# A change to a kernel

A Trainium2 kernel in raw Bass. Each change is traced through the code before it is run; then its result is given, and at the end why.

## The inputs

From the reference program:

~~~python
kernel_name = 'mk_vit_tower_d2_tok_img768_r4_1eecf5'
~~~

The reference program's inputs, by name, type and shape:

~~~text
x: float32 [64, 3, 96, 96]
L0_tok_g1: float32 [36, 768]
L0_tok_W: float32 [192, 768]
L0_tok_b: float32 [192]
L0_tok_g2: float32 [36, 192]
L0_attn_w_qkv: float32 [192, 576]
L0_attn_b_qkv: float32 [576]
L0_attn_scale: float32 [12]
L0_attn_w_proj: float32 [192, 192]
L0_attn_b_proj: float32 [192]
L0_ffn_Wqk: float32 [192, 384]
L0_ffn_bqk: float32 [384]
L0_ffn_Wv: float32 [3, 192, 64]
L0_ffn_bv: float32 [3, 64]
L0_ffn_conv_w: float32 [64, 1, 3]
L0_ffn_conv_b: float32 [64]
L0_ffn_glob: float32 [4, 64]
L0_ffn_pos_bias: float32 [64, 64]
L0_ffn_Wg1: float32 [192, 32]
L0_ffn_bg1: float32 [32]
L0_ffn_Wg2: float32 [32, 3]
L0_ffn_bg2: float32 [3]
L0_ffn_Wp: float32 [192, 192]
L0_ffn_bp: float32 [192]
L1_attn_Wq: float32 [192, 192]
L1_attn_bq: float32 [192]
L1_attn_Wk: float32 [192, 192]
L1_attn_bk: float32 [192]
L1_attn_Wv: float32 [192, 192]
L1_attn_bv: float32 [192]
L1_attn_rel_table: float32 [255, 192]
L1_attn_Wpk: float32 [192, 192]
L1_attn_bpk: float32 [192]
L1_attn_Wpq: float32 [192, 192]
L1_attn_bpq: float32 [192]
L1_attn_Wo: float32 [192, 192]
L1_attn_bo: float32 [192]
L1_ffn_gate_w: float32 [192, 4]
L1_ffn_gate_b: float32 [4]
L1_ffn_gate_center: float32 [4]
L1_ffn_w1: float32 [4, 192, 768]
L1_ffn_b1: float32 [4, 768]
L1_ffn_w2: float32 [4, 768, 192]
L1_ffn_b2: float32 [4, 192]
~~~

## The kernel

This version passes the check below. Parts that the changes do not touch are left out, as marked.

~~~python
from contextlib import ExitStack
import numpy as np
import concourse.bass as bass
from concourse import mybir
F32 = mybir.dt.float32
U32 = mybir.dt.uint32
BF16 = mybir.dt.bfloat16
ALU = mybir.AluOpType
ACT = mybir.ActivationFunctionType
AX = mybir.AxisListType.X
B, CH, IMG, PS = 64, 3, 96, 16
NTOK = (IMG // PS) ** 2
# ... lines 13 to 15 left out
HC = C // 2
H, D = 12, 16
GI = 3
TT = GI * NTOK
NT = 2 * -(-B // (2 * GI))
BP = NT * GI
NP = NT // 2
# ... lines 23 to 25 left out
NE, HID = 4, 768
# ... lines 27 to 39 left out
SLABS = ["o0", "fq", "fk", "fv", "q1", "k1", "v1", "o1", "pk", "pq"]
# ... lines 41 to 43 left out
W_PACK += [(n, 2 * C) for n in SLABS] + [
    ("fg1", 2 * GH), ("fg2", E0), ("fpa", C), ("fpb", C), ("gate", 2 * NE), ("center", NE),
    ("relT", 2 * REL), ("relrevT", 2 * REL), ("rank_up", E0),
    ("rank_down", NE), ("conv", 4), ("b2", NE * C),
    ("before", TT), ("id_high", NT), ("id_low", NT), ("tile_at", NM), ("row_no", TM)]
# ... lines 49 to 66 left out
def build(nc, x_in, tok_in, w_in, moe_in, rel2, rel3, xn_rows, h_rows, out):
    ctx = ExitStack()
    with ctx:
        def sb(name, shape, dtype=F32):
            return ctx.enter_context(nc.sbuf_tensor(name, shape, dtype))
        names = """tok_first tok_consts w_first w_consts w_late side_tables moe_weights load_x0 load_x1 xg_ready ssq_ready tok_ps
# ... lines 73 to 76 left out
            h0 h1 h2 h3 q_ps k_ps v_ps v_copied v_saved v_loaded vblk_ready qz_ready kblk_ready s_ps biased biased2
            row_max centred exped row_sum pn_ready pt_ps pT_ready o_ps oT_ready y_ps
# ... lines 79 to 81 left out
            gwsum f_w_step f_w_ready f_inv l1_q_ps l1_k_ps l1_q_stored l1_k_stored xnT_saved load_xnT
            relT_ps rel_ps rel_dve rel_high rel_act rel_out load_rel
            gate_ps choice_step onehot xn_stored h_stored
# ... lines 85 to 87 left out
        sem = {n: ctx.enter_context(nc.semaphore(n)) for n in names}
# ... lines 89 to 97 left out
        def slab(name):
            return w(name).rearrange("p (c n) -> p c n", c=2)
# ... lines 100 to 114 left out
        xnT_b = sb("xnT_b", [HC + 1, 2, 2, TT])
# ... lines 116 to 207 left out
        id_sum = view(q_flat, sort_at, 128, NM)
        id_hole = view(q_flat, sort_at, 128, NM)
        mx = view(k_flat, moe_at, 128, 2, C)
        mh = view(k_flat, moe_at, 128, 2, C)
        my = view(k_flat, moe_at, 128, 2, C)
        mxT = view(k_flat, moe_at, HC + 1, 2, 2, TM)
        w1_now = tail[0:HC + 1, 0:2 * 2 * HID].rearrange("p (u c n) -> p u c n", u=2, c=2)
        tail_at[0] = 2 * 2 * HID
        hidT = view(tail, tail_at, 128, 2, HID)
        ps = ctx.enter_context(nc.psum_tensor("ps", [128, 8, 512], F32))
        def bk(n):
            return ps[:, n, :]
        def bank(u, n):
            return ps[:, 4 * u + n, :]
        def c1(u, n, rows=TT):
            return col[0:rows, u, n:n + 1]
        wt = tokw("wt").rearrange("p (k n) -> p k n", k=KF)
        ident = tokw("ident")
        load_x = [sem["load_x0"], sem["load_x1"]]
        got_x, got_h, put = ([sem["%s%d" % (n, u)] for u in range(2)] for n in ("got_x", "got_h", "put"))
        KINDS = (0, 1, 2, 4)
        GATE, GATE_P = 17, 6
        stats, mean, rstd_in, rstd, xn_s, xnT_ps, xnT_s = (
            {k: sem["%s%d" % (n, k)] for k in KINDS}
            for n in ("stats", "mean", "rstd_in", "rstd", "xn", "xnT_ps", "xnT"))
# ... lines 233 to 239 stand in the diff
        low_terms_at = rel_flat[0:NT * TT * 8 * NTOK].rearrange("(m x) -> m x", x=8 * NTOK)
        high_terms_at = rel_flat[NT * TT * 8 * NTOK:NT * TT * 12 * NTOK].rearrange("(m x) -> m x", x=4 * NTOK)
        saved = rel3.rearrange("(p t) r x -> p (t r x)", t=2)[:, 0:HC * 2 * 2 * TT].rearrange("p (q x) -> p q x", q=HC)
        v_at = HC * 2 * 2 * TT
        v_saved_at = rel3.rearrange("(p t) r x -> p (t r x)", t=2)[:, v_at:v_at + TT * 2 * C]\
            .rearrange("p (t c) -> p t c", t=TT)
        def tiles_of(i):
            return bass.ds(i * 2, 2)
        def pair_cols(n):
            return col[0:TT, :, n:n + 1]
        block = ctx.enter_context(nc.Block())
        def plain(eng):
            eng.nop(nofuse=True)
        @block.sync
        def _(sp):
            sp.dma_start(x_sb[:, 0, :], x_in[0]).then_inc(load_x[0], 16)
            sp.dma_start(tokc[:, 0:TOK_FIRST], tok_in[:, 0:TOK_FIRST]).then_inc(sem["tok_first"], 16)
            sp.dma_start(x_sb[:, 1, :], x_in[1]).then_inc(load_x[1], 16)
            sp.dma_start(tokc[:, TOK_FIRST:TOK_USED], tok_in[:, TOK_FIRST:TOK_USED]).then_inc(sem["tok_consts"], 16)
            at_mask, at_scale = W_AT["head_mask"][0], W_AT["head_scale"][0]
            for u in range(2):
                rows = slice(64 * u, 64 * u + 64)
                sp.dma_start(head_cols[rows, :], w_in[0:64, at_mask:at_mask + 6]).then_inc(sem["side_tables"], 16)
                sp.dma_start(scale_cols[rows, 1, :], w_in[32:96, at_scale:at_scale + 2])\
                    .then_inc(sem["side_tables"], 16)
# ... lines 265 to 267 left out
            def load_pixels(i, u):
                before = (i - 1) * 2 + u
                sp.wait_ge(sem["xg_ready"], before + 1)
                plain(sp)
                sp.wait_ge(sem["ssq_ready"], GI * (before + 1))
                plain(sp)
                sp.dma_start(x_sb[:, u, :], x_in[i * 2 + u]).then_inc(load_x[u], 16)
            def store_v(i, s):
                sp.wait_ge(sem["v_copied"], s * NP + i + 1)
                plain(sp)
                sp.dma_start(v_saved_at[i], v_rows[s]).then_inc(sem["v_saved"], 16)
            def load_v(i, s, first=False):
                sp.wait_ge(sem["v_saved"], 16 * (s * NP + i + 1))
                if not first:
                    plain(sp)
                    sp.wait_ge(sem["vblk_ready"], s * NP + i)
                plain(sp)
                sp.dma_start(v_sides[s].rearrange("p (b x) -> p b x", b=GI),
                             v_saved_at[i].rearrange("(b j) c -> j b c", b=GI)).then_inc(sem["v_loaded"], 16)
            def save_norm(i):
                sp.wait_ge(xnT_s[2], i + 1)
                plain(sp)
# ... lines 290 to 297 left out
            with sp.Fori(4, NP) as i:
# ... lines 299 to 324 left out
            def load_norm(i, first=False):
                if not first:
                    sp.wait_ge(sem["v_ps"], NP + i)
                    plain(sp)
                sp.dma_start(xnT_a[0:HC].rearrange("p u c t -> p (u c t)"), saved[i]).then_inc(sem["load_xnT"], 16)
            def load_terms(i, first=False):
                if not first:
                    sp.wait_ge(sem["biased2"], i)
                    plain(sp)
# ... lines 334 to 341 left out
            def store_rows(i):
                sp.wait_ge(sem["h3"], i + 1)
                plain(sp)
# ... lines 345 to 347 left out
                plain(sp)
                sp.dma_start(xn_rows.rearrange("(t p) c -> p t c", p=TT)[:, tiles_of(i), :], xn_b[:])\
                    .then_inc(sem["xn_stored"], 16)
# ... lines 351 to 361 left out
            with sp.Fori(3, NP - 1) as i:
# ... lines 363 to 377 left out
        def _(pe):
            def project_tokens(dst, lhs, weights):
                for c in range(2):
                    rows = HC + c
                    last = nc.tensor.matmul(dst, lhs[0:rows, c, :], weights[0:rows, c, :],
                                            start=(c == 0), stop=(c == 1))
                return last
# ... lines 385 to 403 left out
            def project_heads(q, k, q_bank, k_bank, both, q_done, k_done):
                project_wide(bk(q_bank)[:, 0:2 * TT], slab(q), 0, 128, both)
                project_wide(bk(k_bank)[:, 0:2 * TT], slab(k), 0, 128, both)
                project_halves(bk(q_bank)[:, 2 * TT:3 * TT], slab(q), both).then_inc(q_done, 1)
                project_halves(bk(k_bank)[:, 2 * TT:3 * TT], slab(k), both).then_inc(k_done, 1)
            def project_head(name, n, both, done):
                project_wide(bk(n)[:, 0:2 * TT], slab(name), 0, 128, both)
                project_halves(bk(n)[:, 2 * TT:3 * TT], slab(name), both).then_inc(done, 1)
# ... lines 412 to 428 left out
            def transpose_norm(k, i, n=None):
                pe.wait_ge(xn_s[k], i * 2 + 2)
                for u in range(2):
                    for c in range(2):
                        at = (2 * u + c) * TT
                        last = nc.tensor.transpose(bk(norm_bank[k] if n is None else n)[0:HC, at:at + TT],
                                                   norm_out[k][:, u, c * HC:(c + 1) * HC], ident[0:TT, 0:TT])
                last.then_inc(xnT_ps[k], 1)
            def front_v(weights, n, sides=(0, 1)):
                for u in sides:
                    last = project_tokens(bk(n)[0:TT, u * C:(u + 1) * C], xnT_a[:, u], weights)
                last.then_inc(sem["v_ps"], 1) if 1 in sides else None
            def scores(at):
                pe.wait_ge(sem["qz_ready"], at + 1)
                pe.wait_ge(sem["kblk_ready"], at + 1)
                for m in range(3):
                    for b in range(GI):
                        i0, j0 = b * TT, b * NTOK
                        for s in range(2):
                            rows = slice(64 * s, 64 * s + 64)
                            q, k = (qz2, kblk2) if m == 2 else (qz[:, m], kblk[:, m])
                            dst = bk(4 + s)[0:TT, m * 144:(m + 1) * 144].rearrange("p (h j) -> p h j", h=4)
                            last = nc.tensor.matmul(dst, q[rows, i0:i0 + TT], k[rows, :, j0:j0 + NTOK],
                                                    start=(b == 0), stop=(b == GI - 1))
                last.then_inc(sem["s_ps"], 1)
            def turn(at, banks):
                pe.wait_ge(sem["pn_ready"], at + 1)
                for n in range(12):
                    u, k = n // 6, n % 6
                    group = k // 2 * 6 + u * 2 + k % 2 if k < 4 else u * 6 + k
                    last = nc.tensor.transpose(bk(banks[n // 4])[0:SLOT, n % 4 * TT:(n % 4 + 1) * TT],
                                               pp[:, group * 128:group * 128 + SLOT], ident[0:TT, 0:TT])
                    if n % 4 == 3:
                        last.then_inc(sem["pt_ps"], 1)
            def values(at, n):
                for u in range(2):
                    pe.wait_ge(sem["pT_ready"], 3 * at + 2 + u)
                    for b in range(GI):
                        for c in range(2):
                            for r in range(3):
                                p = 3 * c + r
                                i0 = (2 * u + c) * TT + b * NTOK
                                last = nc.tensor.matmul(bk(n)[32 * r:32 * r + 32, i0:i0 + NTOK],
                                                        vblk[0:SLOT, (b * 2 + u) * 6 + p, :],
                                                        pTa[:, 6 * u + p, b * NTOK:(b + 1) * NTOK],
                                                        start=True, stop=True)
                last.then_inc(sem["o_ps"], 1)
            def project_out(at, weights, n):
                pe.wait_ge(sem["oT_ready"], at + 1)
                for u in range(2):
                    last = project_tokens(bk(n)[0:TT, u * C:(u + 1) * C], oT[:, u], weights)
                last.then_inc(sem["y_ps"], 1)
            def ffn_project(i, logits=None):
                pe.wait_ge(xnT_s[1], i + 1)
                project_wide(bk(7)[0:GH, 0:2 * TT], slab("fg1"), 0, GH, xnT_b).then_inc(sem["f_g1_ps"], 1)
                for n, name in enumerate(("fq", "fk")):
                    project_halves(bk(2 + n)[:, 2 * TT:3 * TT], slab(name), xnT_b)
                if logits is not None:
                    ffn_logits(i, logits)
                project_wide(bk(2)[:, 0:2 * TT], slab("fq"), 0, 128, xnT_b).then_inc(sem["f_q_ps"], 1)
                project_wide(bk(3)[:, 0:2 * TT], slab("fk"), 0, 128, xnT_b).then_inc(sem["f_qk_ps"], 1)
            def ffn_gate_v(i, n=None):
                pe.wait_ge(sem["f_g1_ready"], i + 1)
                for u in range(2):
                    project_tokens(bk(7)[0:TT, u * C:(u + 1) * C], xnT_b[:, u], slab("fv"))
# ... lines 494 to 505 left out
            def ffn_v(i):
                for u in range(2):
                    last = project_tokens(bk(7)[0:TT, u * C:(u + 1) * C], xnT_b[:, u], slab("fv"))
# ... lines 509 to 542 left out
            def keep_clock(n, count):
                for _ in range(count):
                    nc.tensor.matmul(bk(n)[:, 0:432], ident, tokw("wt")[:, 0:432], start=True, stop=True)
            def step(n, a, b, c, first=False):
                if b is not None:
# ... lines 548 to 550 left out
                    else:
                        keep_clock(7, 2)
                    turn(b, TURN0)
# ... lines 554 to 557 left out
                if b is not None:
                    pe.wait_ge(sem["vblk_ready"], b + 1)
                    values(b, 3)
                if a is not None:
                    transpose_norm(0, a)
                    if b is None:
                        keep_clock(3, 1)
                if b is not None:
                    if c is not None and not first:
                        pe.wait_ge(sem["l1_q_stored"], c)
                    project_out(b, slab("o0"), 4)
                if a is not None:
                    pe.wait_ge(xnT_s[0], a + 1)
                    project_heads("q0", "k0", 6, 7, xnT_a, sem["q_ps"], sem["k_ps"])
                    front_v(slab("v0"), V0)
# ... lines 573 to 583 left out
                elif n is not None:
# ... lines 585 to 596 left out
                if a is not None:
                    if b is not None and c is None:
                        pe.wait_ge(sem["h1"], b + 1)
                    scores(a)
# ... lines 601 to 604 left out
                if a is not None and b is None:
                    keep_clock(7, 3)
                if b is not None:
                    if a is not None:
                        pe.wait_ge(sem["v_copied"], a + 1)
# ... lines 610 to 616 left out
                if c is not None and n is not None:
                    pe.wait_ge(xnT_s[2], c + 1)
# ... lines 619 to 621 left out
            def finish(b, c, d):
# ... lines 623 to 625 left out
                turn(b, TURN_LAST)
                ffn_scores(c)
                pe.wait_ge(sem["vblk_ready"], b + 1)
                values(b, 3)
                transpose_norm(2, d)
                project_out(b, slab("o0"), 2)
                pe.wait_ge(sem["biased"], b + 1)
                pe.wait_ge(xnT_s[2], d + 1)
                project_heads("q1", "k1", 4, 5, xnT_c, sem["l1_q_ps"], sem["l1_k_ps"])
                keep_clock(3, 1)
                pe.wait_ge(sem["f_v_copied"], c + 1)
                transpose_norm(1, b)
                keep_clock(3, 1)
# ... lines 639 to 647 left out
                for n, (name, table) in enumerate((("pk", "relrevT"), ("pq", "relT"))):
                    at = 2 * n * REL
                    project_features(bk(2)[0:128, at:at + REL], slab(name), 0, 128, slab(table))
                    for u in range(2):
                        last = project_features(bk(2)[64 * u:64 * u + 64, at + REL:at + 2 * REL], slab(name), 128, 64,
                                                slab(table))
                last.then_inc(sem["relT_ps"], 1)
                keep_clock(3, 2)
                ffn_turn(b, 0)
                keep_clock(3, 1)
# ... lines 658 to 661 left out
                pe.wait_ge(xnT_s[2], c + 1)
# ... lines 663 to 665 left out
                keep_clock(3, 2)
                transpose_norm(2, b)
                keep_clock(3, 1)
                pe.wait_ge(xnT_s[2], b + 1)
# ... lines 670 to 680 left out
            keep_clock(7, 3)
# ... lines 682 to 687 left out
            with pe.Fori(1, NP - 3) as i:
# ... lines 689 to 711 left out
                                                tokens[rows, j::NTOK], table[rows, 1, :, at:at + NTOK],
                                                start=True, stop=True)
                last.then_inc(sem["rel_ps"], 1)
            for g in range(6):
                if g == 1:
                    pe.wait_ge(sem["l1_q_stored"], NP)
                if g >= 2:
                    pe.wait_ge(sem["rel_dve"], g - 1)
                    pe.wait_ge(sem["rel_act"], g - 1)
                low_terms(4 * (g % 2), k_flat, pq_pairs, g)
            pe.wait_ge(sem["rel_dve"], 5)
            pe.wait_ge(sem["rel_act"], 5)
            for g in range(6):
                if g >= 2:
                    pe.wait_ge(sem["rel_act"], 6 + g - 1)
                    pe.wait_ge(sem["rel_high"], g - 1)
                high_terms(2 * (g % 2), kT_high, pq_pairs, g)
            pe.wait_ge(sem["rel_act"], 6)
            for g in range(6):
                if g == 1:
                    pe.wait_ge(sem["rel_act"], 12)
                    pe.wait_ge(sem["rel_high"], 6)
                pe.wait_ge(sem["rel_dve"], 6 + max(0, g - 1))
                low_terms(4 * ((g + 1) % 2), q_flat, pk_pairs, g)
            for g in range(6):
# ... lines 737 to 796 stand in the diff
            pe.wait_ge(sem["prefix_ready"], 4)
            nc.tensor.matmul(bk(2)[0:cells, 0:TT], oh_all, ones[0:TT, 0:TT], start=True, stop=True)\
                .then_inc(sem["count_ps"], 1)
            nc.tensor.matmul(bk(0)[0:TT, 0:cells], w("before")[0:TT, :], oh_all, start=True, stop=False)
            pe.wait_ge(sem["count_ready"], 1)
            nc.tensor.matmul(bk(0)[0:TT, 0:cells], count_rows, prefix[:, 0:cells], start=False, stop=True)
            nc.tensor.matmul(bk(3)[0:TT, 0:NE], count_rows, prefix[:, cells:cells + NE], start=True, stop=True)\
                .then_inc(sem["rank_ps"], 1)
            for t in range(NT):
                if t % NP == 0:
                    pe.wait_ge(sem["perm_ready"], 3 + t // NP)
                last = nc.tensor.matmul(bank(0, 2)[:, 0:2 * NM], perm[:, t, :],
                                        tile_id[:, t].rearrange("p d m -> p (d m)"),
                                        start=(t == 0), stop=(t == NT - 1))
            last.then_inc(sem["ids_ps"], 1)
            def expert_of(k):
                return pe.value_load(tile_expert[0:1, bass.ds(k, 1)], min_val=0, max_val=NE - 1)
            def turn_x(p, u):
                k = p * 2 + u
                pe.wait_ge(got_x[u], (p + 1) * 16)
                for c in range(2):
                    last = nc.tensor.transpose(bank(u, 2)[0:HC, c * TM:(c + 1) * TM],
                                               mx[:, u, c * HC:(c + 1) * HC], ident)
                last.then_inc(sem["x_turned_ps"], 1)
            def hidden(p, u):
# ... lines 822 to 851 left out
            keep_clock(7, 5)
            turn_x(0, 0)
            keep_clock(7, 0)
            turn_x(0, 1)
            keep_clock(7, 0)
# ... lines 857 to 859 left out
            with pe.Fori(1, NP - 2) as i:
# ... lines 861 to 869 left out
        def _(dve):
            V = nc.vector
            def norm_stats(k, i):
                c0 = norm_at[k]
                for u in range(2):
                    plain(dve)
                    V.bn_stats(col[0:TT, u, c0:c0 + 6], hres[:, i * 2 + u, :]).then_inc(stats[k], 1)
                for u in range(2):
                    dve.wait_ge(stats[k], i * 2 + u + 1)
                    plain(dve)
                    V.bn_aggr(col[0:TT, u, c0 + 8:c0 + 10], col[0:TT, u, c0:c0 + 6]).then_inc(mean[k], 1)
            def norm_apply(k, i):
                c0 = norm_at[k]
                dve.wait_ge(rstd[k], i + 1)
                for u in range(2):
                    plain(dve)
                    V.tensor_scalar(norm_out[k][:, u, :], hres[:, i * 2 + u, :], c1(u, c0 + 8), c1(u, c0 + 12),
                                    ALU.subtract, ALU.mult).then_inc(xn_s[k], 1)
            def residual(i, src_ps, src_at, n, h_sem):
                dve.wait_ge(src_ps, src_at + 1)
                plain(dve)
# ... lines 891 to 906 left out
            def probabilities(at, n=None):
                p3 = pr_a[:].rearrange("p (g j) -> p g j", j=NTOK)
                dve.wait_ge(sem["exped"], at + 1)
                V.tensor_reduce(row_sum, p3, AX, ALU.add).then_inc(sem["row_sum"], 1)
                dve.wait_ge(sem["row_sum"], 2 * at + 1)
                V.reciprocal(row_sum, row_sum).then_inc(sem["row_sum"], 1)
                if n is not None:
                    embed_norm(n)
                dve.wait_ge(sem["row_sum"], 2 * at + 2)
                V.tensor_tensor(pp[:].rearrange("p (g x) -> p g x", x=64)[:, :, 0:NTOK], p3,
                                row_sum.unsqueeze(2).broadcast_to([TT, 2 * H, NTOK]), ALU.mult)\
                    .then_inc(sem["pn_ready"], 1)
            V.memset(f_q0[:], 0.0)
            V.memset(xnT_a[HC:HC + 1], 1.0)
            V.memset(xnT_b[HC:HC + 1], 1.0)
# ... lines 922 to 946 left out
            def embed_out(i):
                dve.wait_ge(sem["rms2"], i + 1)
                for u in range(2):
                    plain(dve)
# ... lines 951 to 1031 left out
            def step(n, a, b, c, first=False):
# ... lines 1033 to 1036 left out
                if a is not None:
                    norm_apply(0, a)
# ... lines 1039 to 1049 left out
                if b is not None:
                    if c is not None and not first:
                        dve.wait_ge(xnT_ps[2], c)
                    norm_apply(1, b)
# ... lines 1054 to 1061 left out
                if n is None:
                    ffn_gate_hidden(b)
                    residual(c, sem["f_y_ps"], c, 6, sem["h2"])
                    probabilities(a)
# ... lines 1066 to 1068 left out
                    dve.wait_ge(xnT_ps[1], b + 1)
                    norm_apply(2, c)
# ... lines 1071 to 1077 left out
                if c is not None:
                    if b is not None:
                        dve.wait_ge(xnT_ps[1], b + 1)
                    norm_apply(2, c)
                if n is not None:
                    embed_scale(n, 1)
                if a is not None:
                    probabilities(a, n)
# ... lines 1086 to 1089 left out
            def finish(b, c, d):
# ... lines 1091 to 1093 left out
                dve.wait_ge(xnT_ps[2], d + 1)
                norm_apply(1, b)
# ... lines 1096 to 1102 left out
                dve.wait_ge(xnT_ps[1], b + 1)
                norm_apply(2, c)
# ... lines 1105 to 1111 left out
                dve.wait_ge(xnT_ps[2], b)
                norm_apply(2, b)
# ... lines 1114 to 1129 left out
            with dve.Fori(1, NP - 3) as i:
# ... lines 1131 to 1146 left out
            dve.wait_ge(sem["rel_act"], 6)
            dve.wait_ge(sem["rel_dve"], 6)
            for g in range(6):
                n = 4 * ((g + 1) % 2)
                low = rel_low[:, g * GROUP:(g + 1) * GROUP].rearrange("p i r x -> p r i x")
                dve.wait_ge(sem["rel_ps"], 12 + g + 1)
                V.tensor_tensor(low, ps[0:BP, n:n + 4, 0:GROUP * 72].rearrange("p r (i x) -> p r i x", i=GROUP), low,
                                ALU.add).then_inc(sem["rel_dve"], 1)
            dve.wait_ge(sem["rel_act"], 12)
            dve.wait_ge(sem["rel_high"], 6)
            for g in range(6):
                n = 4 * ((g + 1) % 2)
                high = rel_high[:, g * GROUP:(g + 1) * GROUP].rearrange("p i q x -> p q i x")
                dve.wait_ge(sem["rel_ps"], 18 + g + 1)
                V.tensor_tensor(high, ps[0:97, n:n + 2, 0:GROUP * 72].rearrange("p q (i x) -> p q i x", i=GROUP), high,
                                ALU.add).then_inc(sem["rel_dve"], 1)
            def bias_scores(i):
                dve.wait_ge(sem["s_ps"], NP + i + 1)
                dve.wait_ge(sem["load_rel"], (i + 1) * 32)
                scored = ps[0:TT, 4:6, 0:H * NTOK].rearrange("p s (m x) -> p s m x", m=3)
                V.tensor_tensor(by_side[:, :, 0:2], scored[:, :, 0:2],
                                rel_t[:, :, 0:288].rearrange("p u (s x) -> p s u x", s=2), ALU.add)
                V.tensor_tensor(by_side[:, :, 2], scored[:, :, 2], rel_t[:, :, 288:432], ALU.add)\
                    .then_inc(sem["biased2"], 1)
                centre(NP + i, sem["biased2"], i + 1)
            def gate_scores(i):
# ... lines 1173 to 1179 stand in the diff
                same_expert = prefix[:, cells:cells + NE]
                in_use = w("third_mask")[0:TT, 0:1]
                V.tensor_reduce(same_expert, ident[0:cells, 0:cells].rearrange("p (t e) -> p e t", e=NE), AX, ALU.add)\
                    .then_inc(sem["prefix_ready"], 1)
                for digit in ("id_high", "id_low"):
                    last_tile = w(digit)[0:TT, NT - 1:NT]
                    V.tensor_scalar(last_tile, last_tile, in_use, None, ALU.mult).then_inc(sem["prefix_ready"], 1)
                dve.wait_ge(sem["prefix_ready"], 1)
                V.tensor_tensor(prefix[:, 0:cells].rearrange("p (t e) -> p t e", e=NE),
                                w("before")[0:cells, 0:cells].rearrange("p (t e) -> p t e", e=NE),
                                same_expert.unsqueeze(1).broadcast_to([cells, NT, NE]), ALU.mult)\
                    .then_inc(sem["prefix_ready"], 1)
            def choose_experts():
                def over_experts(n):
                    return peak[:, n, :].unsqueeze(2).broadcast_to([TT, NT, NE])
                dve.wait_ge(sem["choice_step"], NP)
                V.tensor_reduce(peak[:, 0, :], logits, AX, ALU.max).then_inc(sem["choice_step"], 1)
                dve.wait_ge(sem["choice_step"], NP + 1)
                V.tensor_tensor(best, logits, over_experts(0), ALU.is_ge).then_inc(sem["choice_step"], 1)
                dve.wait_ge(sem["choice_step"], NP + 2)
                V.tensor_tensor(best, best, w("rank_down")[0:TT, :].unsqueeze(1).broadcast_to([TT, NT, NE]),
                                ALU.mult).then_inc(sem["choice_step"], 1)
                dve.wait_ge(sem["choice_step"], NP + 3)
                V.tensor_reduce(peak[:, 1, :], best, AX, ALU.max).then_inc(sem["choice_step"], 1)
                dve.wait_ge(sem["choice_step"], NP + 4)
                V.tensor_tensor(oh[:], best, over_experts(1), ALU.is_equal).then_inc(sem["choice_step"], 1)
# ... lines 1206 to 1237 stand in the diff
            def sort_op(instruction):
                steps[0] += 1
                instruction.then_inc(sem["sort_step"], 1)
                dve.wait_ge(sem["sort_step"], steps[0])
            def by_expert(flat):
                return flat.rearrange("p (t e) -> p e t", e=NE)
            place3 = place.rearrange("p (e t) -> p e t", e=NE)
            tile_at = w("tile_at")[0:TT, :]
            dve.wait_ge(sem["count_ps"], 1)
            V.tensor_copy(count_rows, bk(2)[0:cells, 0:TT]).then_inc(sem["count_ready"], 1)
            sort_op(V.memset(e_start[:, 0:1], 0.0))
            dve.wait_ge(sem["rank_ps"], 1)
            sort_op(V.tensor_scalar(e_tiles, bk(3)[0:TT, 0:NE], ROUND_UP, ROUND_BIG, ALU.add, ALU.add))
            sort_op(V.tensor_scalar(e_start[:, 1:NE], e_tiles[:, 0:NE - 1], ROUND_BIG, None, ALU.subtract))
            for e in range(2, NE):
                sort_op(V.tensor_tensor(e_start[:, e:e + 1], e_start[:, e - 1:e], e_start[:, e:e + 1], ALU.add))
            sort_op(V.tensor_tensor(place3, e_start.unsqueeze(2).broadcast_to([TT, NE, NT]),
                                    by_expert(bk(0)[0:TT, 0:cells]), ALU.add))
            sort_op(V.tensor_tensor(place3, place3, oh.rearrange("p t e -> p e t"), ALU.mult))
            sort_op(V.tensor_reduce(spot, place.rearrange("p (e t) -> p t e", e=NE), AX, ALU.add))
            sort_op(V.tensor_scalar(tile_start, spot, -ROUND_UP, ROUND_BIG, ALU.add, ALU.add))
            sort_op(V.tensor_scalar(tile_start, tile_start, ROUND_BIG, None, ALU.subtract))
            V.tensor_tensor(spot_in, spot, tile_start, ALU.subtract).then_inc(sem["spot_ready"], 1)
            sort_op(V.tensor_tensor(in_tile, tile_start.unsqueeze(2).broadcast_to([TT, NT, NM]),
                                    tile_at.unsqueeze(1).broadcast_to([TT, NT, NM]), ALU.is_equal))
# ... lines 1263 to 1325 left out
            with dve.Fori(1, NP - 2) as i:
# ... lines 1327 to 1334 left out
        def _(act):
            A = nc.scalar
            def copy_norm(k, i, n=None):
                act.wait_ge(xnT_ps[k], i + 1)
                A.activation(norm_outT[k][0:HC], bk(norm_bank[k] if n is None else n)[0:HC, 0:4 * TT]
                             .rearrange("p (u c t) -> p u c t", u=2, c=2), ACT.Copy).then_inc(xnT_s[k], 1)
            def copy_v(at, n, s, first=False):
# ... lines 1342 to 1344 left out
                A.activation(v_rows[s], bk(n)[0:TT, 0:2 * C], ACT.Copy).then_inc(sem["v_copied"], 1)
            def spread_v(at, s):
                act.wait_ge(sem["v_loaded"], 16 * (at + 1))
                for h in range(2):
                    cols = slice(16 * h, 16 * h + 16)
                    last = A.activation(vblk[64 * h:64 * h + NTOK, :, cols],
                                        v_sides[s].rearrange("p (g x) -> p g x", x=2 * D)[:, :, cols], ACT.Copy)
                last.then_inc(sem["vblk_ready"], 1)
# ... lines 1353 to 1355 left out
            def exponentials(at, scale):
                act.wait_ge(sem["centred"], at + 1)
                A.activation(pr_a[:], sc_a[:], ACT.Exp, scale=scale).then_inc(sem["exped"], 1)
            def copy_turned(at, n, banks):
                act.wait_ge(sem["pt_ps"], 3 * at + n + 1)
                A.activation(pTa[:, 4 * n:4 * n + 4, :],
                             bk(banks[n])[0:SLOT, 0:4 * TT].rearrange("p (k t) -> p k t", k=4), ACT.Copy)\
                    .then_inc(sem["pT_ready"], 1)
            def copy_values(at, n):
                act.wait_ge(sem["o_ps"], at + 1)
                A.activation(oT[0:HC], bk(n)[0:HC, 0:4 * TT].rearrange("p (u c t) -> p u c t", u=2, c=2), ACT.Copy)\
                    .then_inc(sem["oT_ready"], 1)
# ... lines 1368 to 1415 left out
            def ffn_copy_values(i):
                act.wait_ge(sem["f_o_ps"], i + 1)
                values = bk(6)[:, 0:4 * TT].rearrange("p (u c t) -> p u c t", u=2, c=2)
                A.activation(f_oT[0:HD0], values[0:HD0], ACT.Copy)
                A.activation(f_oT[HD0:128, :, 0, :], values[HD0:128, :, 0, :], ACT.Copy).then_inc(sem["f_oT"], 1)
            keep_q = (qT_low, qT_high, 4, "l1_q_ps", "l1_q_stored")
            keep_k = (kT_low, kT_high, 5, "l1_k_ps", "l1_k_stored")
            def keep_qk(i, sides=(keep_q, keep_k)):
                for low, high, n, done, stored in sides:
                    act.wait_ge(sem[done], i + 1)
                    plain(act)
# ... lines 1427 to 1430 left out
            def step(n, a, b, c, first=False):
                if b is not None:
                    for m in range(3):
                        copy_turned(b, m, TURN0)
                if c is not None:
                    gate_exp2(c)
                if b is not None:
                    copy_values(b, 3)
                if a is not None:
                    copy_norm(0, a)
# ... lines 1441 to 1453 left out
                if b is not None:
                    copy_norm(1, b)
                if n is not None:
                    square_embedded(n, 0)
                if a is not None:
                    exponentials(a, 1.0)
                    spread_v(a, 0)
# ... lines 1461 to 1467 left out
                if c is not None:
                    if not first:
                        act.wait_ge(sem["xnT_saved"], c * 16)
                    copy_norm(2, c)
# ... lines 1472 to 1485 left out
            def finish(b, c, d):
                for m in range(3):
                    copy_turned(b, m, TURN_LAST)
                gate_exp(c)
                copy_values(b, 3)
                act.wait_ge(sem["xnT_saved"], d * 16)
                copy_norm(2, d)
# ... lines 1493 to 1495 left out
                copy_norm(1, b)
# ... lines 1497 to 1506 left out
                copy_norm(2, c, 7)
# ... lines 1508 to 1510 left out
                copy_norm(2, b)
# ... lines 1512 to 1524 left out
            step(2, 1, 0, None)
            step(3, 2, 1, 0, first=True)
            with act.Fori(1, NP - 3) as i:
                step(i + 3, i + 2, i + 1, i)
            step(None, NP - 1, NP - 2, NP - 3)
            finish(NP - 1, NP - 2, NP - 3)
            keys_low = rel_low.rearrange("p i r (h j) -> p r i h j", h=2)
            keys_high = rel_high.rearrange("p i q (h j) -> p q i h j", h=2)
            for g in range(6):
                act.wait_ge(sem["rel_ps"], g + 1)
                for r in range(2, 4):
                    last = A.activation(keys_low[:, r, :, :, g * GROUP:(g + 1) * GROUP],
                                        bk(4 * (g % 2) + r)[0:BP, 0:GROUP * 72].rearrange("p (j h i) -> p i h j", j=GROUP, h=2),
                                        ACT.Copy)
                last.then_inc(sem["rel_act"], 1)
            for g in range(6):
                n = 2 * (g % 2)
                act.wait_ge(sem["rel_ps"], 6 + g + 1)
                A.activation(keys_high[:, 0, :, :, g * GROUP:(g + 1) * GROUP],
                             bk(n)[0:97, 0:GROUP * 72].rearrange("p (j h i) -> p i h j", j=GROUP, h=2),
                             ACT.Copy).then_inc(sem["rel_act"], 1)
            def spread_q1(i):
                act.wait_ge(sem["s_ps"], NP + i)
                plain(act)
                part = bass.ds(i * TT, TT)
                A.activation(diagonal(qz[:]), qT_low[:, :, part].rearrange("p u (b n) -> p u b n", b=GI), ACT.Copy)
# ... lines 1551 to 1582 stand in the diff
                    act.wait_ge(sem["moe_ps"], k - 1)
                for half in range(2):
                    act.wait_ge(sem["hid_ps"], 2 * k + 1 + half)
                    A.activation(hidT[:, u, half * 3 * TM:(half + 1) * 3 * TM], bank(u, half)[:, 0:3 * TM],
                                 ACT.Gelu).then_inc(sem["hid_ready"], 1)
            activate(0, 0, True)
            activate(0, 1, True)
            with act.Fori(1, NP - 1) as i:
                for u in range(2):
                    activate(i, u)
            activate(NP - 1, 0)
        @block.gpsimd
        def _(pool):
            G = nc.gpsimd
            def power(k, i):
                c0 = norm_at[k]
                pool.wait_ge(mean[k], i * 2 + 2)
                plain(pool)
                G.tensor_scalar(pair_cols(c0 + 11), pair_cols(c0 + 9), LN_EPS, None, ALU.add).then_inc(rstd_in[k], 1)
                pool.wait_ge(rstd_in[k], i + 1)
                G.tensor_tensor(pair_cols(c0 + 12), pair_cols(c0 + 11), mhalf[0:TT].unsqueeze(2), ALU.pow)\
                    .then_inc(rstd[k], 1)
            def pixel_power(i, u):
                pool.wait_ge(sem["rms1_in"], i * 2 + u + 1)
                G.tensor_tensor(c1(u, 1), c1(u, 0), mhalf[0:TT, 0:1], ALU.pow).then_inc(sem["rms1"], 1)
            def embed_power(i):
# ... lines 1609 to 1613 left out
            def gate_logits(i):
                at = i * GATE
                for u in range(2):
                    pool.wait_ge(sem["f_logits"], i + 1)
                    plain(pool)
# ... lines 1619 to 1636 left out
            def gate_shares(i):
# ... lines 1638 to 1640 left out
                for u in range(2):
                    plain(pool)
                    G.tensor_scalar(gs[:, u, 21:22], gs[:, u, 24:25], gs[:, u, 25:26], gs[:, u, 26:27],
                                    ALU.min, ALU.min).then_inc(sem["gate_step"], 1)
                for u in range(2):
                    pool.wait_ge(sem["gate_step"], at + 5 + u)
                    plain(pool)
# ... lines 1648 to 1652 left out
                for u in range(2):
                    plain(pool)
                    G.tensor_scalar(gs[:, u, 45:46], gs[:, u, 28:29], gs[:, u, 29:30], gs[:, u, 30:31],
                                    ALU.max, ALU.max).then_inc(sem["gate_step"], 1)
                for u in range(2):
                    pool.wait_ge(sem["gate_step"], at + 10 + u)
                    plain(pool)
# ... lines 1660 to 1679 left out
            def step(n, a, b, c, first=False):
                if c is not None:
                    gate_weights(c, a)
                elif a is not None:
# ... lines 1684 to 1725 left out
            with pool.Fori(1, NP - 3) as i:
# ... lines 1727 to 1729 left out
            def spread_k1(i):
                pool.wait_ge(sem["s_ps"], NP + i)
                plain(pool)
# ... lines 1733 to 1735 left out
                plain(pool)
# ... lines 1737 to 1745 left out
            with pool.Fori(1, NP - 3) as i:
# ... lines 1747 to 1772 left out
            pool.wait_ge(sem["xn_stored"], 16 * NP)
# ... lines 1774 to 1798 left out
def layout(a):
# ... lines 1800 to 1819 left out
    slabs = {
# ... lines 1821 to 1826 left out
        "v1": (a["L1_attn_Wv"], a["L1_attn_bv"]), "o1": (a["L1_attn_Wo"], a["L1_attn_bo"]),
        "pk": (a["L1_attn_Wpk"], a["L1_attn_bpk"]), "pq": (a["L1_attn_Wpq"], a["L1_attn_bpq"]),
        "gate": (a["L1_ffn_gate_w"], a["L1_ffn_gate_b"]),
# ... lines 1830 to 1841 left out
    _put(wp, W_AT, "head_mask", (np.arange(HC)[:, None] // D == head).astype(np.float32))
    _put(wp, W_AT, "head_scale", np.repeat(a["L0_attn_scale"], D).reshape(2, HC).T)
# ... lines 1844 to 1876 left out
~~~

## The check

Each version is built for the chip and then run in the instruction-level simulator with its race detector on. The run must end, and the outputs must be finite and agree with the reference within bounds. A version can fail by a data race, a semaphore race, a deadlock, NaN or inf, wrong values, a read of memory that it has not written, or a refusal by the build. The simulator fills memory that was never written with NaN and refuses most reads of bytes that still belong to an earlier tile.

## Change 1, to the kernel above

~~~diff
--- before.py
+++ after.py
@@ -233,7 +233,7 @@
         norm_at = {0: 16, 1: 64, 2: 64, 4: 64}
         norm_out = {0: xn_a, 1: xn_b, 2: xn_b, 4: xn_b}
         norm_outT = {0: xnT_a, 1: xnT_b, 2: xnT_c, 4: xnT_b}
-        norm_bank = {0: 2, 1: 7, 2: 6, 4: 6}
+        norm_bank = {0: 2, 1: 7, 2: 6, 4: 3}
         V0, V1 = 2, 2
         TURN0, TURN_LAST, TURN1, TURN1_LAST = (6, 7, 2), (6, 5, 2), (0, 1, 6), (0, 4, 6)
         rel_flat = rel2.rearrange("t p x -> (t p x)")
@@ -737,60 +737,74 @@
                 pe.wait_ge(sem["rel_dve"], 6 + 5 + g)
                 high_terms(4 * ((g + 1) % 2), qT_high, pk_pairs, g)
             pe.wait_ge(sem["rel_dve"], 18)
-            def step1(a, b, c, n=None, idle=0):
-                if a is not None:
-                    if b is not None:
-                        pe.wait_ge(sem["biased2"], a)
-                    scores(NP + a)
-                    keep_clock(1, idle)
-                if b is not None:
-                    if c is not None:
-                        pe.wait_ge(xnT_s[4], c)
-                    if a is None:
-                        pe.wait_ge(sem["biased2"], NP)
-                    elif c is not None:
-                        pe.wait_ge(sem["choice_step"], c)
-                    turn(NP + b, TURN1 if a is not None else TURN1_LAST)
-                    if a is None:
-                        keep_clock(2, 1)
+            def gate_product(d):
+                pe.wait_ge(xnT_s[4], d + 1)
+                for u in range(2):
+                    last = project_tokens(bk(3)[0:TT, 4 * TT + u * NE:4 * TT + (u + 1) * NE], xnT_b[:, u], slab("gate"))
+                last.then_inc(sem["gate_ps"], 1)
+            def step1(a, b, d, n=None, idle=0, first=False, follows=True):
+                if b is not None:
+                    pe.wait_ge(sem["biased2"], a)
+                scores(NP + a)
+                keep_clock(3, idle)
+                if d is not None:
+                    if not first:
+                        pe.wait_ge(sem["choice_step"], d)
+                    transpose_norm(4, d)
+                if b is not None:
+                    turn(NP + b, TURN1)
+                if d is not None:
+                    gate_product(d)
                 if n is not None:
                     pe.wait_ge(sem["load_xnT"], n * 16 + 16)
                     pe.wait_ge(sem["v_copied"], NP + n)
                     front_v(slab("v1"), V1, (0,))
-                elif a is not None:
-                    keep_clock(3, 1)
+                elif b is not None:
+                    pe.wait_ge(sem["v_copied"], 2 * NP)
+                    keep_clock(V1, 1)
                 if b is not None:
                     pe.wait_ge(sem["vblk_ready"], NP + b + 1)
                     pe.wait_ge(sem["pT_ready"], 3 * (NP + b) + 3)
                     values(NP + b, 0)
                 if n is not None:
                     front_v(slab("v1"), V1, (1,))
-                if c is not None and b is not None:
-                    transpose_norm(4, c)
-                if c is not None:
-                    pe.wait_ge(sem["h3"], c + 1)
-                    pe.wait_ge(sem["choice_step"], c)
-                if b is not None:
+                if b is not None:
+                    if follows:
+                        pe.wait_ge(sem["h3"], b)
                     project_out(NP + b, slab("o1"), 7)
-                if c is not None:
-                    if b is None:
-                        keep_clock(2, 3)
-                        transpose_norm(4, c)
-                        keep_clock(2, 1)
-                    pe.wait_ge(xnT_s[4], c + 1)
-                    for u in range(2):
-                        last = project_tokens(bk(1)[0:TT, u * NE:(u + 1) * NE], xnT_b[:, u], slab("gate"))
-                    last.then_inc(sem["gate_ps"], 1)
+            def last_steps(b):
+                pe.wait_ge(sem["choice_step"], b - 2)
+                transpose_norm(4, b - 2)
+                gate_product(b - 2)
+                pe.wait_ge(sem["biased2"], NP)
+                turn(NP + b, TURN1_LAST)
+                keep_clock(V1, 1)
+                pe.wait_ge(sem["pT_ready"], 3 * (NP + b) + 3)
+                pe.wait_ge(sem["vblk_ready"], NP + b + 1)
+                values(NP + b, 0)
+                pe.wait_ge(sem["choice_step"], b - 1)
+                transpose_norm(4, b - 1)
+                pe.wait_ge(sem["h3"], b)
+                project_out(NP + b, slab("o1"), 7)
+                gate_product(b - 1)
+                keep_clock(V1, 3)
+                pe.wait_ge(sem["choice_step"], b)
+                transpose_norm(4, b)
+                keep_clock(V1, 1)
+                gate_product(b)
+            step1(0, None, None)
             pe.wait_ge(sem["load_xnT"], 16)
             front_v(slab("v1"), V1)
-            step1(0, None, None, 1)
-            step1(1, 0, None, 2, 4)
-            step1(2, 1, 0, 3)
-            with pe.Fori(1, NP - 3) as i:
-                step1(i + 2, i + 1, i, i + 3)
-            step1(NP - 1, NP - 2, NP - 3)
-            step1(None, NP - 1, NP - 2)
-            step1(None, None, NP - 1)
+            pe.wait_ge(sem["load_xnT"], 32)
+            pe.wait_ge(sem["v_copied"], NP + 1)
+            front_v(slab("v1"), V1)
+            step1(1, 0, None, 2, 2, follows=False)
+            step1(2, 1, None, 3)
+            step1(3, 2, 0, 4, first=True)
+            with pe.Fori(1, NP - 4) as i:
+                step1(i + 3, i + 2, i, i + 4)
+            step1(NP - 1, NP - 2, NP - 4)
+            last_steps(NP - 1)
             pe.wait_ge(sem["onehot"], 1)
             pe.wait_ge(sem["fills_ready"], 2)
             oh_all = oh.rearrange("p t e -> p (t e)")
@@ -1173,7 +1187,7 @@
                 dve.wait_ge(sem["gate_ps"], i + 1)
                 plain(dve)
                 V.tensor_tensor(logits[:, tiles_of(i), :],
-                                bk(1)[0:TT, 0:2 * NE].rearrange("p (u e) -> p u e", u=2),
+                                bk(3)[0:TT, 4 * TT:4 * TT + 2 * NE].rearrange("p (u e) -> p u e", u=2),
                                 w("center")[0:TT, :].unsqueeze(1).broadcast_to([TT, 2, NE]), ALU.subtract)\
                     .then_inc(sem["choice_step"], 1)
             def make_prefix():
@@ -1206,32 +1220,33 @@
                 dve.wait_ge(sem["choice_step"], NP + 5)
                 V.tensor_scalar(oh[:, NT - 1, :], oh[:, NT - 1, :], w("third_mask")[0:TT, 0:1], None, ALU.mult)\
                     .then_inc(sem["onehot"], 1)
-            def step1(a, b, c, first=False):
-                if a is not None:
-                    bias_scores(a)
+            def norm_next(c):
+                dve.wait_ge(sem["xn_stored"], c * 16)
+                plain(dve)
+                dve.wait_ge(xnT_ps[4], c)
+                plain(dve)
+                norm_apply(4, c)
+            def step1(a, b, c, d, first=False):
+                bias_scores(a)
                 if c is not None:
-                    if not first:
-                        dve.wait_ge(sem["xn_stored"], c * 16)
-                        plain(dve)
-                    norm_apply(4, c)
-                if a is not None:
-                    probabilities(NP + a)
+                    norm_apply(4, c) if first else norm_next(c)
+                if d is not None:
+                    gate_scores(d)
+                probabilities(NP + a)
                 if b is not None:
                     add_residual(b, sem["y_ps"], NP + b, 7, sem["h3"], 4)
-                if c is not None:
-                    gate_scores(c)
             make_prefix()
-            step1(0, None, None)
-            step1(1, 0, None)
-            step1(2, 1, 0, first=True)
-            with dve.Fori(1, NP - 2) as i:
-                step1(i + 2, i + 1, i)
-            dve.wait_ge(sem["xn_stored"], (NP - 2) * 16)
-            norm_apply(4, NP - 2)
+            step1(0, None, None, None)
+            step1(1, 0, None, None)
+            step1(2, 1, 0, None, first=True)
+            step1(3, 2, 1, 0)
+            with dve.Fori(1, NP - 3) as i:
+                step1(i + 3, i + 2, i + 1, i)
+            gate_scores(NP - 3)
+            norm_next(NP - 2)
             add_residual(NP - 1, sem["y_ps"], 2 * NP - 1, 7, sem["h3"], 4)
             gate_scores(NP - 2)
-            dve.wait_ge(sem["xn_stored"], (NP - 1) * 16)
-            norm_apply(4, NP - 1)
+            norm_next(NP - 1)
             gate_scores(NP - 1)
             choose_experts()
             steps = [0]
@@ -1551,32 +1566,37 @@
                 plain(act)
                 A.activation(q2_diagonal, qT_high[:, part].rearrange("p (b n) -> p b n", b=GI), ACT.Copy)\
                     .then_inc(sem["qz_ready"], 1)
-            def step1(n, a, b, c):
+            def step1(n, a, b, d):
+                if d is not None:
+                    copy_norm(4, d)
                 if b is not None:
                     for m in range(3):
-                        copy_turned(NP + b, m, TURN1 if a is not None else TURN1_LAST)
+                        copy_turned(NP + b, m, TURN1)
                 if n is not None:
                     spread_q1(n)
                 if b is not None:
                     copy_values(NP + b, 0)
-                if a is not None:
-                    exponentials(NP + a, 1.0 / (3.0 * D) ** 0.5)
-                if c is not None:
-                    copy_norm(4, c)
+                exponentials(NP + a, 1.0 / (3.0 * D) ** 0.5)
                 if n is not None:
                     copy_v(NP + n, V1, 1)
-                if a is not None:
-                    spread_v(NP + a, 1)
+                spread_v(NP + a, 1)
+            def last_steps(b):
+                copy_norm(4, b - 2)
+                for m in range(3):
+                    copy_turned(NP + b, m, TURN1_LAST)
+                copy_values(NP + b, 0)
+                copy_norm(4, b - 1)
+                copy_norm(4, b)
             spread_q1(0)
             copy_v(NP, V1, 1)
             step1(1, 0, None, None)
             step1(2, 1, 0, None)
-            step1(3, 2, 1, 0)
-            with act.Fori(1, NP - 3) as i:
-                step1(i + 3, i + 2, i + 1, i)
-            step1(None, NP - 1, NP - 2, NP - 3)
-            step1(None, None, NP - 1, NP - 2)
-            step1(None, None, None, NP - 1)
+            step1(3, 2, 1, None)
+            step1(4, 3, 2, 0)
+            with act.Fori(1, NP - 4) as i:
+                step1(i + 4, i + 3, i + 2, i)
+            step1(None, NP - 1, NP - 2, NP - 4)
+            last_steps(NP - 1)
             def activate(p, u, first=False):
                 k = p * 2 + u
                 if not first:
~~~

### Trace

1. Hunks in order.
- `norm_bank[4]` moves from bank 6 to bank 3.
- PE: gate product split out, written to bank 3 columns 4*TT onward. `step1` carries `d`, three pairs behind `a`. The second `front_v` moves out of `step1(0, ...)`. `last_steps` is new. Banks 0, 1, 2, 3, 6, 7 and 4/5 are touched.
- DVE `gate_scores` reads bank 3 instead of bank 1.
- DVE `step1` takes `d`. `norm_next` waits on `xn_stored` and `xnT_ps[4]`. The gate read precedes `probabilities`.
- ACT: `copy_norm(4, d)` moves to the front of the step, with a new `last_steps`.

2. Sizes. B=64 and GI=3 give NT=22, NP=11. NTOK=36, so TT=108. The gate uses columns 432 to 439 of 512, inside one bank. The transposes use 0 to 431. Both u products run as complete start/stop pairs one after the other, so the second start clears bits of a finished group only. By the Trainium skill's PSUM page it clears bits, not data.

3. Coverage of `d`.
- PE: `step1(3, 2, 0, 4)` does 0; `pe.Fori(1, NP - 4)` is 1..6; `step1(NP - 1, NP - 2, NP - 4)` does 7; `last_steps(10)` does 8, 9, 10.
- ACT: 0, then 1..6, then 7, then 8, 9, 10.
- DVE gate: 0, loop 1..7, then 8, 9, 10. Norm: 0, 1, loop 2..8, then 9, 10.
- Layer 1 `front_v`: 0 and 1 up front, 2, 3, 4, loop 5..10. ACT `copy_v`: 0; 1, 2, 3, 4; loop 5..10.
All are 11 long, and `choose_experts` waits for NP, which matches one `choice_step` per gate.

4. Can bank 3 collide? `transpose_norm(4, d)` waits `choice_step` >= d, so `gate_scores(d-1)` has read. ACT's copy of d-1 ended before `gate_product(d-1)`, which waited `xnT_s[4]` >= d. The gate product for d waits `xnT_s[4], d + 1`, so ACT is out of the bank before PE writes columns 432 onward. DVE reads only after `gate_ps`. PE's next write to the bank is transpose d+1, which waits again. For d=0 the wait is omitted, and no earlier gate exists. `keep_clock(3, idle)` is non-empty only in `step1(1, 0, ...)`, before any norm is there and after `rel_dve` 18. Closed.

5. Banks 0, 1, 6: the old wait on `xnT_s[4]` before `turn` is gone. Is it needed? It guarded bank 6, which the norm no longer uses. Bank 6 and bank 1 were read by `copy_turned` of b-1, covered by `pT_ready` 3*(NP+b-1)+3. Bank 0 was read by `copy_values(b-1)`, covered by `oT_ready` in `project_out`. The old `choice_step` wait guarded the gate in bank 1, also moved. `TURN1_LAST` uses bank 4; `pe.wait_ge(sem["biased2"], NP)` stands before it.

6. Bank 7: `project_out(NP + b)` needs the residual b-1 read. The wait `h3` >= b is that. For b=0 `follows=False` skips nothing. `last_steps` has `h3` >= 10, met by residual 9.

7. Bank 2: the second `front_v` waits `load_xnT` 32 and `v_copied` NP+1, so both xnT_a and the bank are free and filled. In the tail, `keep_clock(V1, 1)` follows `v_copied` 2*NP; ACT's `copy_v(NP+10)` comes in the loop trip i=6. After it nobody but PE touches bank 2 until the count. `scores(NP)` now precedes the first `front_v`: it needs qz and kblk. ACT issues `spread_q1(0)` before `copy_v(NP, ...)`, so no cycle there; `spread_k1` waits only `s_ps` NP in its printed start.

8. SBUF buffers.
- xn_b: `norm_next(c)` waits the store of c-1 and `xnT_ps[4]` >= c, the transpose of c-1. The second wait is needed now that the gate of c-1 comes later, and it is present.
- xnT_b: copy d waits for transpose d, which is behind `gate_product(d-1)` on PE, and the tensor engine page says matmuls complete in program order.
- pp: `probabilities(NP+a)` waits `exped`; ACT's `exponentials` still follows `copy_values(NP + b)`, hence the turn of b=a-1.
- vblk: `spread_v(NP+a)` follows the same `copy_values`.
- col statistics: norm c still precedes `add_residual(c+1)`: (3,2,1,0) does norm 1 then residual 2; the tail does norm 9 then residual 10.

9. Deadlock, early trip. DVE (3,2,1,0): bias 3 needs scores 3. Norm 1 needs transpose 0, which PE issues right after scores 3, needing only norm 0 from the preceding DVE step. Gate 0 needs `gate_product(0)`, after turn 2, which needs probabilities 2, already issued in the previous DVE step. ACT copies norm 0 first, then turned 2, matching PE order. Probabilities 3 needs exp 3, after `copy_values` 2, which needs PE values 2; these need `pT_ready` and `vblk_ready` of 2, both earlier on ACT. Residual 2 needs project 2, which waits `h3` >= 2 from the previous step. No cycle.

10. Middle trip a=7: PE scores 7, `choice_step` >= 4 (gate 3 in DVE step 6), transpose 4. DVE norm 5 waits `xnT_ps[4]` >= 5, exactly that, and `xn_stored` 80 for store 4. Norm 4 was produced in step 6. Gate 4 follows. ACT copy 4 heads its step. Consistent.

11. Last trips. PE step 10 handles d=7, with gate 6 done in DVE step 9. DVE (10,9,8,7): norm 8 needs transpose 7, gate 7 needs product 7, residual 9 needs project 9. `last_steps`: `choice_step` 8, transpose 8, product 8, turn 10, values 10. DVE gate 8 gives 9; norm 9 waits `xnT_ps` 9, met by transpose 8. PE transposes 9, then project 10 needs `oT_ready`; ACT does `copy_values` 10 before copy 9. DVE residual 10, then gate 9 gives 10, norm 10 waits transpose 9, PE transposes 10, gate 10. No cycle.

12. SP and Pool. Their bodies are largely left out. Apart from the first `front_v` (step 7), their printed inputs (`v_ps`, `v_copied`, `vblk_ready`, `biased2`, `h3`, `s_ps`, `mean[4]`) keep their step relative to `a`: norm c is at a=c+2 before and after, residual b at a=b+1, v fronts at n=a+1. The new waits of DVE on `xnT_ps[4]` involve only PE and DVE work of the same or an earlier step, so through them SP gains no new prerequisite visible in the lines.

13. After the loop: `bk(3)[0:TT, 0:NE]` and `bk(2)` are written after `onehot`, hence after gate 10 was read. Operands are legal: DVE takes one PSUM input in `gate_scores`.

14. Weighing: no fault survives. The riskiest new access is the transpose into bank 3, shared by ACT's copy and DVE's gate read; `pe.wait_ge(sem["choice_step"], d)` together with `xnT_s[4]` closes it. The remaining doubt is the left-out order on SP and Pool. The forecast is a pass.

Verdict before the run: it passes the check (chance of passing: 88 in 100).

### Result

The version passed the check.

## Why change 1 passed

A near version failed with a data race:

~~~text
PsumBankConflict: PSUM bank conflict (core 0): PE WRITE(ps) and the earlier DVE READ(ps) both use PSUM bank 7, partitions 0-31, and nothing orders them: the earlier instruction is DVE instruction #595 and engine PE is only synchronized with DVE instructions through #594.
Prior Instruction I-4105 : DVE TensorTensor out=[dt.float32@hres_set:[[4224, 108], [1, 384]]] in=[dt.float32@ps_set+3584:[[4096, 108], [1, 384]], dt.float32@hres_set:[[4224, 108], [1, 384]]] op=AluOpType.add  update:S[h3]++1
[cut]
~~~

From that version to this one:

~~~diff
--- before.py
+++ after.py
@@ -743,5 +743,5 @@
                     last = project_tokens(bk(3)[0:TT, 4 * TT + u * NE:4 * TT + (u + 1) * NE], xnT_b[:, u], slab("gate"))
                 last.then_inc(sem["gate_ps"], 1)
-            def step1(a, b, d, n=None, idle=0, first=False):
+            def step1(a, b, d, n=None, idle=0, first=False, follows=True):
                 if b is not None:
                     pe.wait_ge(sem["biased2"], a)
@@ -770,5 +770,5 @@
                     front_v(slab("v1"), V1, (1,))
                 if b is not None:
-                    if d is not None:
+                    if follows:
                         pe.wait_ge(sem["h3"], b)
                     project_out(NP + b, slab("o1"), 7)
@@ -799,5 +799,5 @@
             pe.wait_ge(sem["v_copied"], NP + 1)
             front_v(slab("v1"), V1)
-            step1(1, 0, None, 2, 2)
+            step1(1, 0, None, 2, 2, follows=False)
             step1(2, 1, None, 3)
             step1(3, 2, 0, 4, first=True)
~~~

The fragile place is PSUM bank 7. Each layer-1 `project_out(NP + b, slab("o1"), 7)` overwrites the bank that DVE's `add_residual(b - 1, ...)` reads.

`pe.wait_ge(sem["h3"], b)` holds PE until that read is done. The near version guarded it with `if d is not None:`. With the gate product three pairs behind `a`, `step1(2, 1, None, 3)` has a predecessor (b=0) but no `d`. Projection 1 could therefore overwrite bank 7 while residual 0 was being read.

The message fits. DVE #595 is an add reading 384 columns of bank 7 and updating `h3`. PE was synchronized only through #594, likely the `pn_ready` product of `probabilities(NP + 1)`, which DVE issues just before residual 0 and which `turn` waits for.

Now `follows=True` applies the wait to b=1 as `h3` >= 1. Only `step1(1, 0, None, 2, 2, follows=False)` skips it, where b=0 has no earlier layer-1 residual. The wait on `rel_dve` 18 covers the earlier DVE reads of that bank. The kernel before the change waited `h3` >= c+1, with c=0 at b=1.

The deciding rule is that two engines on one PSUM bank and quadrant must be ordered. It comes from the Trainium skill's PSUM page and from the message.

The trace in hindsight. Step 6 decided it: residual b-1 must have been read, `h3` >= b supplies that, b=0 needs nothing, and the tail waits for 10. Step 14 ranks bank 3 as the riskiest access, while the near fault lay in bank 7, which step 6 had already closed. Recounted: gate columns 432 to 439, PE loop 1..6, DVE loop 1..7, `choice_step` reaching NP, and `xn_stored` 80 at norm 5 all hold. Step 12, and step 7 on `spread_k1`, rested partly on left-out SP and Pool lines; the pass settles those doubts for the simulator. A chip run is not run.

To carry over. When a pipeline stage is moved to a later trip, check each wait that was conditioned on that stage's argument: a wait protecting another buffer must follow that buffer's own previous reader, in the fill trips as well.
